# A change to a kernel

A Trainium2 kernel in raw Bass. Each change is traced through the code before it is run; then its result is given, and at the end why.

## The inputs

From the reference program:

~~~python
kernel_name = 'mk_hybrid_d1_jaxref_r4_e9aa7d'
~~~

The reference program's inputs, by name, type and shape:

~~~text
L0_attn_a_x: float32 [8, 512, 256]
L0_attn_a_w_qkv: float32 [256, 3072]
L0_attn_a_w_conv: float32 [16, 1, 13, 1]
L0_attn_a_w_fc: float32 [1024, 256]
L0_attn_a_b_fc: float32 [256]
L0_attn_b_Wq: float32 [256, 256]
L0_attn_b_Wk: float32 [256, 256]
L0_attn_b_Wv: float32 [256, 256]
L0_attn_b_Wo: float32 [256, 256]
L0_ffn_v_first: float32 [4, 512, 256]
L0_ffn_capital_shares: float32 [3]
L0_ffn_ln1_w: float32 [256]
L0_ffn_ln1_b: float32 [256]
L0_ffn_ln2_w: float32 [256]
L0_ffn_ln2_b: float32 [256]
L0_ffn_Wr: float32 [256, 256]
L0_ffn_Wv: float32 [256, 256]
L0_ffn_Wo: float32 [256, 256]
L0_ffn_Ws: float32 [256, 256]
L0_ffn_K_rwkv: float32 [2, 256, 1024]
L0_ffn_V_rwkv: float32 [2, 1024, 256]
L0_ffn_conf_rwkv: float32 [2, 256]
L0_ffn_W1: float32 [256, 256]
L0_ffn_W2: float32 [256, 256]
L0_ffn_W3: float32 [256, 256]
L0_ffn_conf_trans: float32 [256]
L0_ffn_w_diff: float32 [256]
L0_ffn_W_aff: float32 [256, 3]
L0_ffn_W_bridge: float32 [256, 256]
~~~

## The kernel

This version passes the check below. Parts that the changes do not touch are left out, as marked.

~~~python
from contextlib import ExitStack
import concourse.bass as bass
import numpy as np
from concourse import mybir
from concourse.alu_op_type import AluOpType as ALU
F32 = mybir.dt.float32
F32R = mybir.dt.float32r
BF16 = mybir.dt.bfloat16
ACT = mybir.ActivationFunctionType
AX_X = mybir.AxisListType.X
MAX_ALL = bass.bass_isa.ReduceOp.max
P = 128
B, T, C = 8, 512, 256
TT = T // P
# ... lines 15 to 17 left out
HA, DA, M = 16, 64, 64
LG = T // M
NP = HA // 2
# ... lines 21 to 29 left out
HT = HID // P
# ... lines 31 to 35 left out
        self.data = [ctx.enter_context(nc.psum_tensor(f"bank{b}", [P, T], F32)) for b in range(8)]
# ... lines 37 to 42 left out
        self.before = list(banks.used)
# ... lines 44 to 71 left out
class Core:
    def __init__(self, nc, ctx):
# ... lines 74 to 76 left out
        self.ident = ctx.enter_context(nc.sbuf_tensor("ident", [P, P], F32))
# ... lines 78 to 80 left out
        self.last, self.signals = None, Signals(nc)
# ... lines 82 to 84 left out
        self.last, self.signals = self.signals, Signals(self.nc)
    def clear_last(self, eng):
# ... lines 87 to 89 left out
        for first, end in zip(starts, ends):
            eng.sem_clear(range(first, end))
def sbuf(nc, ctx, name, shape, dtype=F32):
    return ctx.enter_context(nc.sbuf_tensor(name, shape, dtype))
HALVES = 2
BATCHES_H = B // HALVES
LANDMARKS_H = BATCHES_H * M
PROJ = NP
GP = NP // 2
GROUPS = NP // GP
def landmarks(core, la, dram):
    nc, banks, x = core.nc, core.banks, core.x
    with ExitStack() as ctx:
        sem = core.signals.sem
        buf = lambda name, shape: sbuf(nc, ctx, name, shape)
# ... lines 105 to 109 left out
        neg_max, row_sum, row_rcp = (buf(n, [P, B, NP]) for n in ("lm_neg_max", "lm_row_sum", "lm_row_rcp"))
# ... lines 111 to 143 left out
        with nc.Block() as block:
            @block.sync
            def _(sp):
# ... lines 147 to 149 left out
                def store_landmarks(half):
                    for i in range(PROJ - len(homes["proj"]), PROJ):
                        sp.wait_ge(*read("proj", half, i))
                    for b in range(half * BATCHES_H, (half + 1) * BATCHES_H):
                        for src, dst in ((ql, la.ql), (kl, la.kl)):
                            sp.dma_start(dst[b].rearrange("p (j m) -> p j m", m=M), src[:, :, b * M:(b + 1) * M]).then_inc(
# ... lines 156 to 172 left out
                sp.dma_start(core.ident[:], dram["ident"]).then_inc(core.ident_loaded, 16)
# ... lines 174 to 188 left out
            def _(act):
# ... lines 190 to 196 left out
                def take_sums(b):
                    act.wait_ge(*full("pool", b))
                    nc.scalar.activation(xsum[:, :, b * M:(b + 1) * M], fl.data("pool", b)[:, 0:CT * M].rearrange("p (k m) -> p k m", k=CT),
                                         ACT.Copy).then_inc(fl.released("pool", b), 1)
                def project(half, i):
                    act.wait_ge(*full("proj", half, i))
                    dst, scale = (ql, DA ** -0.5 / LG) if i < PROJ // 2 else (kl, 1.0 / LG)
                    j = 2 * i % NP
                    nc.scalar.activation(dst[:, j:j + 2, half * LANDMARKS_H:(half + 1) * LANDMARKS_H],
                                         fl.data("proj", half, i)[:].rearrange("p (j m) -> p j m", j=2), ACT.Copy, scale=scale).then_inc(
# ... lines 207 to 210 left out
                def take_turned(b):
# ... lines 212 to 214 left out
                    nc.scalar.activation(aT_of(b), grid(fl.data("aT", b)), ACT.Copy).then_inc(fl.released("aT", b), 1)
# ... lines 216 to 231 left out
                nc.scalar.activation(la.wv[0][:].rearrange("p k n -> p (k n)"), wv_raw, ACT.Copy).then_inc(s["wv_hi"], 1)
# ... lines 233 to 277 left out
            def _(dve):
# ... lines 279 to 286 left out
                def shift(b):
                    dve.wait_ge(*full("sim", b))
                    v.tensor_reduce(neg_max[:, b], grid(fl.data("sim", b)), AX_X, ALU.max, negate=True).then_inc(s["max_done"], 1)
                    dve.wait_ge(s["max_done"], b + 1)
                    v.tensor_tensor(a[:, b], grid(fl.data("sim", b)), spread(neg_max[:, b]), ALU.add).then_inc(fl.released("sim", b), 1)
                def rows(b):
                    dve.wait_ge(s["exp_done"], b + 1)
                    v.tensor_reduce(row_sum[:, b], a[:, b], AX_X, ALU.add).then_inc(s["sum_done"], 1)
# ... lines 295 to 298 left out
                def columns(b):
                    dve.wait_ge(*read("aT", b))
                    v.tensor_reduce(la.sums[:, 1, b], aT_of(b), AX_X, ALU.add).then_inc(s["columns_summed"], 1)
                for half in range(2):
                    first = half * BATCHES_H
                    for b in range(first, first + BATCHES_H):
                        shift(b)
                        if b > first:
                            rows(b - 1)
                    rows(first + BATCHES_H - 1)
# ... lines 309 to 385 left out
class AttentionA:
# ... lines 387 to 401 left out
        self.a_in, self.at = sbuf(nc, ctx, "a_in", [P, NP, M]), sbuf(nc, ctx, "at", [P, NP, M])
        self.loaded, self.loads = signals.sem("weights_a_loaded"), 0
        self.landmarks_loaded, self.a_loaded = signals.sem("a_landmarks_loaded"), signals.sem("a_a_loaded")
    def load(self, eng, dram):
        rows = lambda ap: ap.rearrange("(j p) c -> p j c", p=P)
        for dst, src in (
# ... lines 408 to 410 left out
            eng.dma_start(dst[:], src).then_inc(self.loaded, 16)
            self.loads += 16
    def load_landmarks(self, eng, n):
        for src, dst in ((self.kl, self.kl_diag), (self.ql, self.ql_diag)):
            for h in (slice(0, M), slice(M, 2 * M)):
                eng.dma_start(dst[h, :, h], src[bass.ds(n, 1), h, :].rearrange("b p (j m) -> (b p) j m", m=M)).then_inc(
                    self.landmarks_loaded, 16)
    def load_a(self, eng, n):
        for src, dst in ((self.a, self.a_in), (self.aT, self.at)):
            eng.dma_start(dst[:].rearrange("p j m -> p (j m)"), src[bass.ds(n, 1), :, :].rearrange("b p c -> (b p) c")).then_inc(
# ... lines 421 to 425 left out
def layer_a(core, la, dram):
# ... lines 427 to 429 left out
    with ExitStack() as ctx:
        sem = core.signals.sem
        buf = lambda name, shape: sbuf(nc, ctx, name, shape)
        stats, mv, rstd = buf("a_stats", [P, TT, 6]), buf("a_mv", [P, TT, 2]), buf("a_rstd", [P, TT])
        xn, wv, v, kl_diag, ql_diag, p_diag, avT_diag, i7, i15, i13, a_in, at = (
            la.xn, la.wv, la.v, la.kl_diag, la.ql_diag, la.p_diag, la.avT_diag, la.i7, la.i15, la.i13, la.a_in, la.at)
# ... lines 436 to 469 left out
        fills = Fills(banks, [(n, i % 4) for i, n in enumerate(order)] + [(("av3", 0), 4), (("av3", 1), 5), (("y", 0), 4), (("y", 1), 5)], B)
# ... lines 471 to 479 left out
        part_at = {name: i for i, name in enumerate(parts_of)}
# ... lines 481 to 489 left out
        with nc.Block() as block:
# ... lines 491 to 502 left out
            def _(dve):
# ... lines 504 to 519 left out
                def shift1(it, f):
# ... lines 521 to 523 left out
                    nc.vector.tensor_reduce(neg_max1[:, f], scores, AX_X, ALU.max, negate=True).then_inc(s["max1_done"], 1)
# ... lines 525 to 527 left out
                def sums1(it, f):
                    t, half = f % TT, f // TT
                    dve.wait_ge(s["exp1_done"], it * 2 * TT + f + 1)
                    nc.vector.tensor_reduce(sum1[:, f], heads(probs1[:, t, half * 512:(half + 1) * 512]), AX_X, ALU.add).then_inc(
# ... lines 532 to 534 left out
                def max3(it, j):
                    dve.wait_ge(*fills.full(it, "s3", j))
                    nc.vector.tensor_reduce(neg_max3[:, j:j + 1], fills.data("s3", j)[:], AX_X, ALU.max, negate=True).then_inc(
# ... lines 538 to 547 left out
                def step(fl, it, i):
# ... lines 549 to 554 left out
                    for g in range(GROUPS):
# ... lines 556 to 559 left out
                        elif name[0] == "u":
# ... lines 561 to 565 left out
                        elif name in (("wz", RESTORE), ("wz", ITERS - 1)):
# ... lines 567 to 576 left out
                def batch(it, last, mark):
# ... lines 578 to 583 left out
                    for m, name in enumerate(("u", "g")):
# ... lines 585 to 625 left out
                for side in range(2):
                    nc.vector.tensor_reduce(top[:, side:side + 1], la.sums[:, side].rearrange("p b j -> p (b j)"), AX_X, ALU.max).then_inc(
# ... lines 628 to 658 left out
            def _(act):
                def copy(it, dst, name):
                    act.wait_ge(*fills.full(it, *name))
                    nc.scalar.activation(dst, fills.data(*name)[:], ACT.Copy).then_inc(fills.released(*name), 1)
                def first_part(it, *name):
                    act.wait_ge(*fills.full(it, *name))
                    nc.scalar.activation(parts_of[name][0], fills.data(*name)[:], ACT.Copy).then_inc(s["hi_done"], 1)
# ... lines 666 to 670 left out
                def exp3(it, j):
                    act.wait_ge(s["max3_done"], it * NP + j + 1)
                    nc.scalar.activation(e3[:, j % 2], fills.data("s3", j)[:], ACT.Exp, bias=neg_max3[:, j:j + 1],
                                         accum_out=sum3[:, j:j + 1]).then_inc(fills.released("s3", j), 1)
                def step(fl, it, i):
                    name = INVERSE_STEPS[i]
                    for g in range(GROUPS):
# ... lines 678 to 680 left out
                        if name[0] == "wz" and name[1] == ITERS - 1:
                            nc.scalar.activation(group(inverse, g), double(fl, *name, g)[:, :, 1, :], ACT.Copy).then_inc(
                                fl.released(*name, g), 1)
                        elif name == ("wz", RESTORE):
                            nc.scalar.activation(z[:, g], double(fl, *name, g)[:, :, 0, :], ACT.Copy)
                            nc.scalar.activation(wz[:, g, :, 1, :], double(fl, *name, g)[:, :, 1, :], ACT.Copy).then_inc(
                                fl.released(*name, g), 1)
                        else:
                            if name[0] == "wz":
                                done = nc.scalar.activation(wz[:, g], double(fl, *name, g), ACT.Copy)
                            else:
                                done = nc.scalar.activation(wz[:, g, :, 0, :], single(fl, *name, g), ACT.Copy,
                                                            scale=la.inv_bound[:, 0:1] if name[0] == "w0" else 1.0)
                            done.then_inc(fl.released(*name, g), 1)
                def batch(it, last, mark):
# ... lines 696 to 699 left out
                    for m, name in enumerate(("u", "g")):
# ... lines 701 to 731 left out
                    for h in halves:
                        done = nc.scalar.activation(avT_diag[h, :, h], heads(fills.data("avT")[:])[h], ACT.Copy)
# ... lines 734 to 741 left out
            def _(pe):
# ... lines 743 to 748 left out
                def from_xn(it, name, t, weight):
                    data = begin(it, *name)
                    for n, (k, a, b) in enumerate(steps):
# ... lines 752 to 756 left out
                def values(it, half, mark):
                    for t in range(TT):
# ... lines 759 to 765 left out
                        elif t % 2 == 0:
                            mark(13 + t // 2)
                def scores3(it, j):
                    data = begin(it, "s3", j)
                    for n, (k, a, b) in enumerate(steps):
                        last = nc.tensor.matmul(data[:], g[a][:, k, j * P:(j + 1) * P], xnT[b][:, k, :], start=n == 0, stop=n == len(steps) - 1)
                    last.then_inc(fills.filled("s3", j), 1)
                def turn3(it, j):
                    pe.wait_ge(*fills.read(it, "s3", j))
                    data = begin(it, "e3T", j)
                    for t in range(TT):
                        last = nc.tensor.transpose(data[:, t * P:(t + 1) * P], e3[:, j % 2, t * P:(t + 1) * P], core.ident[:])
                    last.then_inc(fills.filled("e3T", j), 1)
                def values3(it, j):
# ... lines 780 to 786 left out
                    for t in range(TT):
                        for hh in range(2):
                            last = nc.tensor.matmul(
                                data[hh * M:(hh + 1) * M, jj * M:(jj + 1) * M], e3T[:, j % 2, t * P + hh * M:t * P + (hh + 1) * M],
                                v[:, t, (2 * jj + hh) * DA:(2 * jj + hh + 1) * DA], start=t == 0, stop=t == TT - 1,
                                skip_group_check=True)
# ... lines 793 to 799 left out
                def step(fl, it, i):
                    name = INVERSE_STEPS[i]
                    for g in range(GROUPS):
# ... lines 803 to 810 left out
                        elif name[0] == "t":
                            last = products(data, wz[:, g, :, 0, :], t1[:, g])
                        elif name[0] == "u":
                            last = products(data, wz[:, g, :, 0, :], t3[:, g])
                        elif name[0] == "w":
# ... lines 816 to 828 left out
                def convolve(it, j):
                    data = begin(it, "c", j)
                    for t in range(TT):
                        lo, hi = max(0, t * P - PAD), min(T, (t + 1) * P + PAD)
                        off = lo - (t * P - PAD)
                        for hh in range(2):
                            h = 2 * j + hh
                            last = nc.tensor.matmul(
                                data[hh * M:(hh + 1) * M, lo:hi], probs1[:, t, h * M:(h + 1) * M],
                                la.band[:, h, off:off + hi - lo], start=t == 0, stop=t == TT - 1, skip_group_check=True)
                    last.then_inc(fills.filled("c", j), 1)
                def batch(it, last, mark):
# ... lines 841 to 843 left out
                    for k in range(CT):
                        data = begin(it, "xT", k)
                        for t in range(TT):
                            last = nc.tensor.transpose(data[:, t * P:(t + 1) * P], xn[:, t, k * P:(k + 1) * P], core.ident[:])
# ... lines 848 to 900 left out
                    for j in range(1, NP + 1):
# ... lines 902 to 909 left out
                        for t in range(TT):
                            for n, (a, b) in enumerate(PASSES):
                                last = nc.tensor.matmul(
                                    fills.data("y", t // 2)[:, t % 2 * C:(t % 2 + 1) * C], conv[a][:, (j - 1) % CONV_RING, t * P:(t + 1) * P],
                                    fc[b][:, j - 1, :], start=j == 1 and t % 2 == 0 and n == 0, stop=j == NP and n == 2,
                                    skip_group_check=True)
# ... lines 916 to 919 left out
ROWS = RT * P
TILES = B * T // ROWS + 1
# ... lines 922 to 931 left out
RAW_RING = 3
# ... lines 933 to 962 left out
def router(core, ff, moe, ctx, dram, x_out):
    nc, banks, x = core.nc, core.banks, core.x
    run, prepares = ff.run, ff.run == 0
    buf = lambda name, shape, dtype=F32: sbuf(nc, ctx, f"{name}_{run}", shape, dtype)
# ... lines 967 to 973 left out
        buf(n, [P, TT]) for n in ("f_var1", "f_part", "f_part2", "f_var2", "f_rstd2", "f_var3", "f_rstd3"))
# ... lines 975 to 998 left out
    names = ("stats_done", "mv_done", "norm_steps", "xn_done", "xq_done", "xT_hi", "gate_done", "gate2_done", "g_hi", "g_lo", "x1_added",
             "stats2_done", "mv2_done", "norm2_steps", "hq_done", "hT_hi", "t_hi", "t_lo", "route_steps", "sig_done", "x_steps",
             "position_done", "counted", "consts_done", "empty_done", "offsets_done", "flags_done", "w_hi_done", "w_lo_done", "biased", "k_ready", "last_t_lo")
# ... lines 1002 to 1010 left out
    piece_at = {name: n for n, name in enumerate(pieces)}
# ... lines 1012 to 1020 left out
    for n, (name, _, _) in enumerate(parts):
# ... lines 1022 to 1029 left out
        src = raw[piece_at[name] % RAW_RING]
# ... lines 1031 to 1042 left out
    for j in range(B + 1):
# ... lines 1044 to 1051 left out
        elif j == B:
# ... lines 1053 to 1062 left out
    fl = Fills(banks, [(name, n % 8) for n, name in enumerate(order)])
    full, free, read = (lambda *n: fl.full(0, *n)), (lambda *n: fl.free(0, *n)), (lambda *n: fl.read(0, *n))
    with nc.Block() as block:
        @block.sync
        def _(sp):
# ... lines 1068 to 1070 left out
            def load_raw(n):
# ... lines 1072 to 1077 left out
                dst = raw[n % RAW_RING]
                if name[0] == "K":
                    src = dram["K_rwkv"][name[1], name[2] * P:(name[2] + 1) * P, :]
                    dst = dst[:]
                elif name[0] == "V":
                    src = by_rows(dram["V_rwkv"][name[1], name[2] * HID // 2:(name[2] + 1) * HID // 2, :])
                    dst = dst[:].rearrange("p (k n) -> p k n", k=HT // 2)
                else:
                    src = by_rows(dram[name])
                    dst = dst[:, 0:CT * C].rearrange("p (k n) -> p k n", k=CT)
                sp.dma_start(dst, src).then_inc(raw_loaded[n % RAW_RING], 16)
# ... lines 1089 to 1093 left out
            if prepares:
                for n, name in enumerate(("ln1_w", "ln1_b", "ln2_w", "ln2_b")):
# ... lines 1096 to 1098 left out
                for dst, name in ((wsT, "WsT"), (w2, "W2"), (raw_router[:], "router")):
                    sp.dma_start(dst, by_rows(dram[name])).then_inc(small_loaded, 16)
                load_raw(2)
            else:
                def fetch(name):
                    for part, dst in enumerate(square[name]):
                        sp.dma_start(flat_sq(dst), moe.square[name][part]).then_inc(back[name], 16)
# ... lines 1106 to 1111 left out
            for dst, name in ((raw_tri, "tri"), (ids, "ids"), (starts, "starts")):
                sp.dma_start(dst[:], dram[name]).then_inc(consts_loaded, 16)
# ... lines 1114 to 1156 left out
        def _(dve):
# ... lines 1158 to 1195 left out
            def route(n):
# ... lines 1197 to 1210 left out
                after(v.tensor_reduce(top[:], bids[:], AX_X, ALU.max))
# ... lines 1212 to 1217 left out
                after(v.tensor_reduce(wc[:], conf[:], AX_X, ALU.add))
# ... lines 1219 to 1227 left out
            def place(n):
                ready(full("rank", n), (s["position_done"], n * 5 + 4))
                nc.vector.tensor_tensor(position[:, n], fl.data("rank", n)[:, 0:TT], down_by[:], ALU.subtract).then_inc(s["position_done"], 1)
                nc.vector.tensor_reduce(up_count[:], up[:], AX_X, ALU.add).then_inc(s["counted"], 1)
# ... lines 1232 to 1246 left out
            def constants():
                ready((consts_loaded, CONSTS))
                for dst, src, value in ((tri, raw_tri, 0.0), (ones, raw_tri, 1.0)):
                    if value:
                        done = nc.vector.tensor_scalar(dst[:], src[:], 0.0, value, ALU.mult, ALU.add)
                    else:
                        done = nc.vector.tensor_copy(dst[:], src[:])
                    done.then_inc(s["consts_done"], 1)
                nc.vector.memset(earlier[:], 0.0).then_inc(s["consts_done"], 1)
# ... lines 1256 to 1293 left out
            if prepares:
# ... lines 1295 to 1297 left out
                for k in range(CT):
                    nc.vector.tensor_scalar(offsets[:, k, :], core.ident[:], 0.0, norm_of(3, k), ALU.mult, ALU.add).then_inc(
                        s["offsets_done"], 1)
            turned_lo(0)
            for j in range(B + 1):
# ... lines 1303 to 1333 left out
                elif j == B:
# ... lines 1335 to 1356 left out
        def _(pool):
# ... lines 1358 to 1407 left out
            for j in range(B + 1):
# ... lines 1409 to 1421 left out
                elif j < B:
# ... lines 1423 to 1431 left out
        def _(act):
            def first_part(name, dst, done):
                act.wait_ge(*full(*name))
                nc.scalar.activation(dst, fl.data(*name)[:], ACT.Copy).then_inc(s[done], 1)
            def gated(name, dst, bias_name, done):
                for k in range(CT):
                    act.wait_ge(*full(*name, k))
                    nc.scalar.activation(dst[:, k], fl.data(*name, k)[:], ACT.Sigmoid, bias=bias_of(bias_name, k)).then_inc(
# ... lines 1440 to 1442 left out
            def prepare(j):
                for part_name in PREPARED.get(j, []):
# ... lines 1445 to 1447 left out
                    elif name != "WsW2":
                        act.wait_ge(raw_loaded[piece_at[name] % RAW_RING], 16 * (piece_at[name] // RAW_RING + 1))
                    src, (hi, _), scale = section(*part_name)
                    nc.scalar.activation(hi, src, ACT.Copy, scale=scale).then_inc(s["w_hi_done"], 1)
            def take(name, dst, at, size):
                act.wait_ge(*full(name))
                return nc.scalar.activation(dst, fl.data(name)[:, at:at + size], ACT.Copy)
# ... lines 1455 to 1471 left out
            for j in range(B + 1):
                m = j - 1
                if j < B:
# ... lines 1475 to 1477 left out
                    for k in range(CT):
                        act.wait_ge(*read("v", j, k))
                        nc.scalar.activation(gT[0][:, k], g[:, k], ACT.Copy).then_inc(s["g_hi"], 1)
# ... lines 1481 to 1483 left out
                if prepares:
                    if j == 0:
                        act.wait_ge(*full("product"))
                        nc.scalar.activation(product[:].rearrange("p k n -> p (k n)"), fl.data("product")[:], ACT.Copy).then_inc(
# ... lines 1488 to 1497 left out
                def turned_logits():
                    act.wait_ge(*full("route", m))
                    nc.scalar.activation(logitsT[0:8, :], fl.data("route", m)[0:8, :], ACT.Copy).then_inc(fl.released("route", m), 1)
# ... lines 1501 to 1503 left out
                def third():
                    for k in range(CT):
                        act.wait_ge(*read("u", m, k))
                        nc.scalar.activation(tT[0][:, k], gt[:, k], ACT.Copy).then_inc(s["t_hi"], 1)
# ... lines 1508 to 1522 left out
                if prepares and j in (2, 3):
                    act.wait_ge(*full("kb", j - 2))
                    nc.scalar.activation(ff.k_bias[j - 2][:], fl.data("kb", j - 2)[:, 0:HT], ACT.Copy).then_inc(fl.released("kb", j - 2), 1)
# ... lines 1526 to 1528 left out
        def _(pe):
# ... lines 1530 to 1533 left out
            def weights(name):
# ... lines 1535 to 1538 left out
            def to_features(name, weight, src, outs=range(CT)):
                for o in outs:
                    data = begin(*name, o)
                    for n, (k, a, b) in enumerate(steps):
# ... lines 1543 to 1545 left out
            def to_tokens(name, src, weight):
                for bank in range(2):
                    data = begin(*name, bank)
                    for t in (2 * bank, 2 * bank + 1):
                        for n, (k, a, b) in enumerate(steps):
# ... lines 1551 to 1553 left out
            def turn(name, src):
                for k in range(CT):
                    data = begin(*name, k)
                    for t in range(TT):
                        last = nc.tensor.transpose(data[:, t * P:(t + 1) * P], src(t, k), core.ident[:])
                    last.then_inc(fl.filled(*name, k), 1)
            def biases(name, piece, norm, column, outs, first, ends):
                pe.wait_ge(raw_loaded[piece_at[piece] % RAW_RING], 16 * (piece_at[piece] // RAW_RING + 1))
                for o, k, at in outs:
                    last = nc.tensor.matmul(fl.data(*name)[:, column + o:column + o + 1], raw[piece_at[piece] % RAW_RING][:, at:at + P],
                                            norm_of(norm, k), start=first and (o, k) == outs[0][0:2], stop=ends, skip_group_check=True)
# ... lines 1565 to 1575 left out
            for j in range(B + 1):
                m = j - 1
                if j < B:
                    for k in range(CT):
                        pe.wait_ge(*read("xT", j, k))
                    if j == 0:
                        weights("Wr")
                    to_features(("r", j), "Wr", xT)
                    if j == 0:
                        weights("Wv")
                    to_features(("v", j), "Wv", xT)
                if prepares and j == 0:
# ... lines 1588 to 1597 left out
                    for k in range(CT):
                        nc.tensor.matmul(data[:, 8:16], offsets[:, k, :], raw_router[:, k, :], start=False, stop=False, skip_group_check=True)
                    pe.wait_ge(*read("product"))
                    for o in range(CT):
                        for k in range(CT):
                            last = nc.tensor.matmul(data[:, 4 + o:5 + o], product[:, k, o * P:(o + 1) * P], norm_of(1, k), start=False,
                                                    stop=k == CT - 1, skip_group_check=True)
# ... lines 1605 to 1608 left out
                def route():
                    for k in range(CT):
                        pe.wait_ge(*read("hT", m, k))
                    if m == 0:
                        weights("router")
                    data = begin("route", m)
                    for n, (k, a, b) in enumerate(steps):
                        last = nc.tensor.matmul(data[0:8, :], router_w[a][:, k, :], hT[b][:, k], start=n == 0, stop=n == len(steps) - 1)
                    last.then_inc(fl.filled("route", m), 1)
                def turn_logits():
                    pe.wait_ge(*read("route", m))
                    data = begin("routeT", m)
                    for t in range(TT):
                        last = nc.tensor.transpose(data[:, t * 8:(t + 1) * 8], logitsT[0:8, t * P:(t + 1) * P], core.ident[0:8, 0:8])
                    last.then_inc(fl.filled("routeT", m), 1)
                def attention():
                    if j == 0:
                        weights("Wo")
                    pe.wait_ge(s["g_lo"], (j + 1) * CT)
                    to_tokens(("att", j), gT, "Wo")
                def third():
                    if m == 0:
                        weights("W3")
                    pe.wait_ge(*((s["last_t_lo"], CT) if j == B else (s["t_lo"], (m + 1) * CT)))
                    to_tokens(("w3", m), tT, "W3")
                def rank():
                    pe.wait_ge(s["counted"], m * 3 + 1)
                    data = begin("rank", m)
                    if m == 0:
                        pe.wait_ge(s["consts_done"], 3)
                    nc.tensor.matmul(data[:, 0:TT], tri[:], up[:], start=True, stop=False, skip_group_check=True)
                    for t in range(1, TT):
                        nc.tensor.matmul(data[:, t:TT], ones[:], up[:, t - 1:t].to_broadcast([P, TT - t]), start=False, stop=False,
                                         skip_group_check=True)
                    last = nc.tensor.matmul(data[:, 0:TT], ones[:], earlier[:].to_broadcast([P, TT]), start=False, stop=True,
                                            skip_group_check=True)
# ... lines 1645 to 1653 left out
                elif j == B:
# ... lines 1655 to 1660 left out
                else:
                    if j == 0:
                        weights("WsW2")
                    to_features(("s", j), "WsW2", xT)
                    if m >= 0:
                        route()
                        if m == 0:
                            weights("W1")
# ... lines 1669 to 1686 left out
def experts(core, ff, moe, ctx, x_out):
    nc, banks = core.nc, core.banks
    run = ff.run
    buf = lambda name, shape, dtype=F32: sbuf(nc, ctx, f"{name}_{run}", shape, dtype)
# ... lines 1691 to 1715 left out
    with nc.Block() as block:
# ... lines 1717 to 1790 left out
        def _(act):
            def turned_hi(i):
                act.wait_ge(*full("hT", i))
                nc.scalar.activation(flat(hT[0][:, i % 2]), fl.data("hT", i)[:], ACT.Copy).then_inc(s["hT_hi"], 1)
# ... lines 1795 to 1813 left out
        def _(pe):
# ... lines 1815 to 1818 left out
            def turn(i):
                pe.wait_ge(rows_loaded[i % 2], 16 * (i // 2 + 1))
                data = begin("hT", i)
                for k in range(CT):
                    for t in range(RT):
                        last = nc.tensor.transpose(data[:, k * ROWS + t * P:k * ROWS + (t + 1) * P], rows[:, i % 2, t, k * P:(k + 1) * P],
                                                   core.ident[:])
                last.then_inc(fl.filled("hT", i), 1)
            def hidden(q):
# ... lines 1828 to 1833 left out
                for half in range(2):
                    for n, (k, a, b) in enumerate(steps):
# ... lines 1836 to 1839 left out
            def second(q, expert):
# ... lines 1841 to 1844 left out
                for half in range(2):
                    chunk = 2 * c + half
                    values = [w[:, bass.ds(expert, 1), chunk, :].rearrange("p e c -> p (e c)") for w in ff.v]
                    for t in range(RT):
                        for n, (a, b) in enumerate(PASSES):
                            last = nc.tensor.matmul(fl.data("e", i)[:, t * C:(t + 1) * C], h2[a][:, q % SQ_RING, half, t * P:(t + 1) * P],
                                                    values[b], start=chunk == 0 and n == 0 and t == 0, stop=chunk == HT - 1 and n == 2,
                                                    skip_group_check=True)
# ... lines 1853 to 1866 left out
                second(q, expert)
                if c == 0 and i + 1 < TILES:
                    turn(i + 1)
NQUADS = HB // QUAD
PAIRS_B = HB // 2
PAIRS_H = PAIRS_B // 2
HEADS_H = HB // 2
PAIRS_ALL = B * PAIRS_B
# ... lines 1875 to 1880 stand in the diff
LEAD = 7
FRONT = {"stats": -15, "xn": -14, "xT": -13, "qk": (-12, -11, -8, -7), "v": (-7, -6), "max": (-2, 2)}
BACK = {"att": 11, "out": (12, 15)}
FIRST_SLOT, SLOTS = FRONT["stats"], PAIRS_ALL + PAIRS_B + 1
UNITS = (((0, 3, 0),), ((0, 2, P), (0, 0, 0)), ((1, 3, 0),), ((1, 2, P), (1, 0, 0)), ((0, 1, 0), (1, 1, 2 * P)))
def layer_b(core, moe, dram):
    nc, banks, x = core.nc, core.banks, core.x
    with ExitStack() as ctx:
        sem = core.signals.sem
# ... lines 1890 to 1897 stand in the diff
        parts = [buf(f"b_part{c}", [P, 2, T], BF16) for c in range(3)]
        stacked = [[buf(f"b_{side}_stacked{b}", [P, HEADS_H, T], BF16) for b in range(STACK_BUFS)] for side in ("q", "k")]
        neg_max, rest = buf("b_neg_max", [P, 2, TT, HEADS_H]), buf("b_max_rest", [P, TT, HEADS_H])
        max_parts, max_rows = buf("b_max_parts", [P, 2, TT, MAX_PARTS, HEADS_H], BF16), buf("b_max_rows", [P, 2, T], BF16)
        one_rows = buf("b_one_rows", [P, T], BF16)
        v = buf("b_v", [P, 2, TT, HB, 2 * DB])
        probsT = buf("b_probsT", [P, PROBS_RING, len(UNITS), T])
        oT = buf("b_oT", [P, T])
# ... lines 1906 to 1908 left out
        names = ("loaded", "consts_done", "ones_done", "rows_done", "rows_stored", "rows_loaded", "stats_done", "mv_done", "var_done", "rstd_done", "xn_done", "turn_done", "rot_done",
# ... lines 1910 to 1916 left out
        SPLITS, ROWS = 5, slice(0, MAX_PARTS * HEADS_H)
# ... lines 1918 to 1922 left out
        def steps_at(slot, offsets):
            return [(n, i) for i, offset in enumerate(offsets) for n in [batch_at(slot, offset)] if n is not None]
# ... lines 1925 to 1946 left out
        for slot in range(FIRST_SLOT, SLOTS):
            for u in range(len(UNITS)):
# ... lines 1949 to 1963 left out
        last_unit = len(UNITS) - 1
        with nc.Block() as block:
            @block.sync
            def _(sp):
# ... lines 1968 to 1970 left out
                def spread(n, step):
# ... lines 1972 to 1977 left out
                    if half >= STACK_BUFS and side == 0:
                        sp.wait_ge(*full("st", (half - STACK_BUFS + 1) * PAIRS_H - 1, last_unit))
                    sp.wait_ge(s["parts_stored"], (at - 1) * 48)
                    for row, c in enumerate((Q_PARTS, K_PARTS_B)[side]):
# ... lines 1982 to 1985 left out
                for dst, name in ((wq, "WqT"), (wk, "WkT"), (wv, "WvT"), (wo, "WoT")):
                    sp.dma_start(dst[:], dram[name].rearrange("(k p) n -> p k n", p=P)).then_inc(s["loaded"], 16)
                for dst, name in ((cos, "cos"), (sin, "sin"), (raw_masks, "masks")):
                    sp.dma_start(dst[:], dram[name]).then_inc(s["loaded"], 16)
# ... lines 1990 to 1998 left out
                for side in range(2):
                    for row, c in enumerate((Q_PARTS, K_PARTS_B)[side]):
# ... lines 2001 to 2019 left out
            def _(dve):
# ... lines 2021 to 2037 left out
                def swap(n, step):
# ... lines 2039 to 2042 left out
                    elif at >= 2:
# ... lines 2044 to 2051 left out
                    ready((s["keys_turned"], 1))
                    v_.tensor_tensor(rotated[:, 1], rotated[:, 1], swapped[:, 1], ALU.add).then_inc(s["keys_rotated"], 1)
                    ready((s["hi_done"], 2))
                    v_.tensor_tensor(rotated[:, 1], rotated[:, 1], parts[0][:, 1], ALU.subtract).then_inc(s["keys_rest"], 1)
                    ready((s["mid_done"], 2))
                    v_.tensor_tensor(parts[2][:, 1], rotated[:, 1], parts[1][:, 1], ALU.subtract).then_inc(s["keys_split"], 1)
                def maximum(pair, u):
                    half = half_of(pair)
                    if u == 0 and pair % PAIRS_H == 0 and half >= 2:
# ... lines 2061 to 2073 stand in the diff
                    ready(full("o", quad))
                    if q == 0 and n:
                        ready(full("attT", n - 1, CT - 1))
                    if quad:
                        ready((s["att_done"], quad))
                    o = fl.data("o", quad)[:].rearrange("p (t h d) -> p t h d", t=TT, h=QUAD)
                    nc.vector.reciprocal(rcp[:], o[:, :, :, DB]).then_inc(s["rcp_done"], 1)
                    ready((s["rcp_done"], quad + 1))
# ... lines 2082 to 2091 left out
                for slot in range(FIRST_SLOT, SLOTS):
# ... lines 2093 to 2097 left out
                    for u in range(len(UNITS)):
# ... lines 2099 to 2114 left out
            def _(pool):
# ... lines 2116 to 2136 left out
                def split_max(n, f):
                    half = n * 2 + f
                    src, out = neg_max[:, half % 2], lambda c: max_parts[:, half % 2, :, c, :]
# ... lines 2140 to 2145 left out
                    for u in range(last_unit + 1):
# ... lines 2147 to 2168 left out
            def _(act):
                def copy(dst, name, size=T):
                    act.wait_ge(*full(*name))
                    return nc.scalar.activation(dst, fl.data(*name)[:, 0:size], ACT.Copy).then_inc(fl.released(*name), 1)
# ... lines 2173 to 2179 left out
                def high(n, step):
# ... lines 2181 to 2184 left out
                    elif at >= 4:
                        act.wait_ge(s["parts_stored"], (at - 3) * 48)
                    nc.scalar.activation(parts[0][:, at % 2], rotated[:, at % 2], ACT.Copy).then_inc(s["hi_done"], 1)
                def middle(n, step):
                    at = n * 4 + step
                    act.wait_ge(*((s["keys_rest"], 1) if (n, step) == FIRST_KEYS else (s["rest_done"], by_pool(at))))
                    nc.scalar.activation(parts[1][:, at % 2], rotated[:, at % 2], ACT.Copy).then_inc(s["mid_done"], 1)
                def take(name):
# ... lines 2193 to 2197 left out
                    if kind == "v":
# ... lines 2199 to 2202 left out
                        for t in range(2):
                            done = nc.scalar.activation(v[:, n % 2, 2 * k + t, :, 0:DB],
                                                        fl.data(*name)[:, t * C:(t + 1) * C].rearrange("p (h d) -> p h d", d=DB), ACT.Copy)
                        done.then_inc(fl.released(*name), 1)
                    if kind == "max":
# ... lines 2208 to 2211 left out
                        nc.scalar.activation(max_rows[ROWS, half % 2], fl.data(*name)[ROWS, :], ACT.Copy).then_inc(fl.released(*name), 1)
# ... lines 2213 to 2216 left out
                            act.wait_ge(*full("out", n - 1, 1))
                        copy(attT[:, name[2]], name)
                def return_max(n, f):
                    half = n * 2 + f
                    b = half % STACK_BUFS
                    if half >= STACK_BUFS:
                        act.wait_ge(*full("st", (half - STACK_BUFS + 1) * PAIRS_H - 1, last_unit))
                    act.wait_ge(s["max_stored"], 16 * (half + 1))
# ... lines 2225 to 2232 stand in the diff
                            exponentials(slot, u)
                        if u == 0:
                            for n, f in steps_at(slot - 1, FRONT["max"]):
                                return_max(n, f)
                        if u == 1:
                            for n, step in steps_at(slot - 1, FRONT["qk"]):
                                high(n, step)
                        if u == 2:
# ... lines 2241 to 2251 left out
                        take(name)
            @block.tensor
            def _(pe):
                def begin(*name):
                    pe.wait_ge(*free(*name))
                    return fl.data(*name)
                def scores(pair, u, turned):
                    name = ("st" if turned else "s", pair, u)
# ... lines 2260 to 2285 stand in the diff
                    if kind == "xT":
                        pe.wait_ge(s["xn_done"], (n + 1) * TT)
                    if kind == "attT":
                        pe.wait_ge(s["att_done"], (n + 1) * NQUADS)
                    if kind in ("qk", "v"):
                        for k in range(CT):
                            pe.wait_ge(*read("xT", n, k))
                    if kind == "out":
# ... lines 2294 to 2300 left out
                    if kind in ("xT", "attT"):
                        src, k = (xn if kind == "xT" else att), name[2]
                        for t in range(TT):
                            last = nc.tensor.transpose(data[:, t * P:(t + 1) * P], src[:, t, k * P:(k + 1) * P], core.ident[:])
# ... lines 2305 to 2314 left out
                    if kind == "max":
                        for t in range(TT):
                            last = nc.tensor.matmul(data[0:MAX_PARTS * HEADS_H, t * P:(t + 1) * P],
                                                    max_parts[:, (n * 2 + name[2]) % 2, t].rearrange("p c h -> p (c h)"), ident16[:], start=True,
                                                    stop=True)
                    if kind == "o":
                        for t in range(TT):
                            last = nc.tensor.transpose(data[:, t * P:(t + 1) * P], oT[:, t * P:(t + 1) * P], core.ident[:])
                    last.then_inc(fl.filled(*name), 1)
                def products(quad, tiles):
                    n, q = divmod(quad, NQUADS)
                    if 0 in tiles:
                        for k in range(CT):
                            pe.wait_ge(*read("v", n, k))
                        pe.wait_ge(*read("st", quad * 2 + 1, last_unit))
                        begin("pv", quad)
                    data = fl.data("pv", quad)
                    for kt in tiles:
                        size = T - kt * P
                        for i in range(QUAD):
                            pair, e = quad * 2 + i // 2, i % 2
                            u, at = {0: (2 * e, 0), 1: (2 * e + 1, P), 2: (4, 2 * P * e), 3: (2 * e + 1, 0)}[kt]
                            last = nc.tensor.matmul(data[i * 32:(i + 1) * 32, kt * P:], v[:, n % 2, kt, q * QUAD + i, :],
                                                    probsT[:, pair % PROBS_RING, u, at:at + size], start=kt == 0, stop=kt == TT - 1,
                                                    skip_group_check=True)
# ... lines 2340 to 2342 left out
                pe.wait_ge(s["consts_done"], CONSTS)
                for slot in range(FIRST_SLOT, SLOTS):
                    for u in range(len(UNITS)):
# ... lines 2346 to 2369 left out
        core = Core(nc, ctx)
# ... lines 2371 to 2381 left out
def shape_constants():
    ident = np.eye(P, dtype=np.float32)
    centre = np.zeros((P, BAND), np.float32)
    centre[np.arange(P), np.arange(P) + PAD] = 1
    feature = np.arange(P) % DB
    frequency = np.float32(1) / np.float32(10000) ** (np.arange(0, DB, 2, dtype=np.float32) / np.float32(DB))
    angle = np.arange(T, dtype=np.float32)[None, :] * frequency[feature // 2][:, None]
    sign = np.where(feature % 2 == 0, np.float32(-1), np.float32(1))[:, None]
    above = np.where(np.arange(P)[None, :] > np.arange(P)[:, None], np.float32(-1e30), np.float32(0))
    return {
        "ident": ident,
        "i64": np.concatenate([np.eye(M, dtype=np.float32)] * 2),
        "tri": np.triu(np.ones((P, P), np.float32), 1),
        "ids": np.arange(T, dtype=np.float32).reshape(TT, P).T,
        "starts": np.tile(np.arange(TILES, dtype=np.float32) * ROWS, (P, 1)),
        "band_centre": centre,
# ... lines 2398 to 2404 stand in the diff
    for p in range(P):
        out[p, :, p:p + TAPS] = taps[:, ::-1]
    return out.reshape(P, HA * BAND)
def kernel(**inputs):
    import concourse.bacc as bacc
    from concourse.bass_utils import run_bass_kernel_spmd
    a = {n[len("L0_attn_a_"):]: np.asarray(v) for n, v in inputs.items() if n.startswith("L0_attn_a_")}
    b = {n[len("L0_attn_b_"):]: np.asarray(v) for n, v in inputs.items() if n.startswith("L0_attn_b_")}
    f = {n[len("L0_ffn_"):]: np.asarray(v) for n, v in inputs.items() if n.startswith("L0_ffn_")}
    by_partition = lambda v: v.reshape(CT, P).T
    router = np.concatenate(
        [f["conf_rwkv"].T, f["conf_trans"][:, None], f["w_diff"][:, None], f["W_aff"], np.zeros((C, 1), np.float32)], axis=1)
# ... lines 2417 to 2427 left out
    for name, array in arrays.items():
        staged[f"in_{name}_dram"] = np.ascontiguousarray(array)
# ... lines 2430 to 2434 left out
~~~

## The check

Each version is built for the chip and then run in the instruction-level simulator with its race detector on. The run must end, and the outputs must be finite and agree with the reference within bounds. A version can fail by a data race, a semaphore race, a deadlock, NaN or inf, wrong values, a read of memory that it has not written, or a refusal by the build. The simulator fills memory that was never written with NaN and refuses most reads of bytes that still belong to an earlier tile.

## Change 1, to the kernel above

~~~diff
--- before.py
+++ after.py
@@ -1875,6 +1875,7 @@
 Q_PARTS, K_PARTS_B = (0, 0, 1, 1, 0, 2), (0, 1, 0, 1, 2, 0)
 STACK = len(Q_PARTS) * DB
 MAX_PARTS = 3
+LARGEST = 3e38
 STACK_BUFS = 4
 PROBS_RING = 4
 FIRST_KEYS = (0, 1)
@@ -1890,8 +1891,8 @@
         buf = lambda name, shape, dtype=F32: sbuf(nc, ctx, name, shape, dtype)
         wq, wk, wv, wo = (buf(n, [P, CT, C]) for n in ("wq_b", "wk_b", "wv_b", "wo_b"))
         cos, sin = buf("cos", [P, T]), buf("sin", [P, T])
-        raw_masks = buf("b_raw_masks", [P, 4 * P])
-        ident16, masks = buf("ident16", [P, P], BF16), buf("masks16", [P, 2, 2 * P], BF16)
+        raw_masks = buf("b_raw_masks", [P, (TT + 2) * P])
+        ident16, masks = buf("ident16", [P, P], BF16), buf("masks16", [P, 2 * P], BF16)
         stats, mv, var1, rstd = buf("b_stats", [P, TT, 6]), buf("b_mv", [P, TT, 2]), buf("b_var", [P, TT]), buf("b_rstd", [P, TT])
         xn, xnT = buf("b_xn", [P, TT, C]), buf("b_xnT", [P, CT, T])
         rotated, swapped = buf("b_rotated", [P, 2, T]), buf("b_swapped", [P, 2, T])
@@ -2061,13 +2062,10 @@
                         ready((s["max_split"], (half - 1) * SPLITS))
                     ready(full("s", pair, u))
                     data, head = fl.data("s", pair, u), pair % PAIRS_H * 2
-                    if u == last_unit:
-                        last = nc.vector.tensor_reduce(neg_max[:, half % 2, 1, head:head + 2], data[:].rearrange("p (h n) -> p h n", h=2), AX_X,
-                                                       ALU.max, negate=True)
-                    else:
-                        for e, t, at in UNITS[u]:
-                            last = nc.vector.tensor_reduce(neg_max[:, half % 2, t, head + e:head + e + 1], data[:, at:at + (t + 1) * P], AX_X,
-                                                           ALU.max, negate=True)
+                    for e, t, at in UNITS[u]:
+                        size = (t + 1) * P
+                        last = nc.vector.tensor_tensor_reduce(data[:, at:at + size], data[:, at:at + size], raw_masks[:, T - size:T], -1.0, LARGEST,
+                                                              ALU.add, ALU.min, accum_out=neg_max[:, half % 2, t, head + e:head + e + 1])
                     last.then_inc(fl.released("s", pair, u), 1)
                 def divide(quad):
                     n, q = divmod(quad, NQUADS)
@@ -2225,8 +2223,8 @@
                     act.dma_start(stacked[0][b][STACK:STACK + MAX_PARTS, :, :],
                                   max_out[half].rearrange("(c h) t -> c h t", h=HEADS_H)).then_inc(max_loaded[b], 16)
                 act.wait_ge(s["loaded"], LOADS)
-                for dst, src in ((ident16[:], core.ident), (masks[:].rearrange("p a n -> p (a n)"), raw_masks)):
-                    nc.scalar.activation(dst, src[:], ACT.Copy).then_inc(s["consts_done"], 1)
+                for dst, src in ((ident16, core.ident[:]), (masks, raw_masks[:, T:])):
+                    nc.scalar.activation(dst[:], src, ACT.Copy).then_inc(s["consts_done"], 1)
                 for slot in range(FIRST_SLOT, SLOTS):
                     for u in range(len(UNITS)):
                         if turned_at(slot) is not None:
@@ -2260,26 +2258,20 @@
                     b, head = half_of(pair) % STACK_BUFS, pair % PAIRS_H * 2
                     rows = slice(0, STACK + MAX_PARTS) if turned else slice(0, STACK)
                     data = begin(*name)
-                    mask = masks[:, int(turned)]
-                    if u == last_unit:
-                        at = 0 if turned else P
-                        region = data[:].rearrange("p (h n) -> p h n", h=2)[:, :, at:at + P]
-                        nc.tensor.matmul(region, ident16[:], mask.rearrange("p (h n) -> p h n", h=2), start=True, stop=False,
-                                         skip_group_check=True)
-                    elif len(UNITS[u]) == 1:
-                        at = 0 if turned else 3 * P
-                        nc.tensor.matmul(data[:, at:at + P], ident16[:], mask[:, 0:P], start=True, stop=False, skip_group_check=True)
-                    else:
-                        region = data[:, 0:2 * P] if turned else data[:].rearrange("p (h n) -> p h n", h=4)[:, 0:4:3, :]
-                        src = mask if turned else mask.rearrange("p (h n) -> p h n", h=2)
+                    if turned:
+                        if u == last_unit:
+                            region, src = data[:].rearrange("p (h n) -> p h n", h=2)[:, :, 0:P], masks[:].rearrange("p (h n) -> p h n", h=2)
+                        else:
+                            n = len(UNITS[u]) * P
+                            region, src = data[:, 0:n], masks[:, 0:n]
                         nc.tensor.matmul(region, ident16[:], src, start=True, stop=False, skip_group_check=True)
-                    for e, t, at in UNITS[u]:
+                    for n, (e, t, at) in enumerate(UNITS[u]):
                         size = (t + 1) * P
                         q, k = stacked[0][b][rows, head + e], stacked[1][b][rows, head + e]
                         tile, first = ((TT - 1 - t) * P, (TT - 1 - t) * P) if turned else (t * P, 0)
                         weights, moving = (k, q) if turned else (q, k)
-                        last = nc.tensor.matmul(data[:, at:at + size], weights[:, tile:tile + P], moving[:, first:first + size], start=False,
-                                                stop=True, skip_group_check=True)
+                        last = nc.tensor.matmul(data[:, at:at + size], weights[:, tile:tile + P], moving[:, first:first + size],
+                                                start=not turned and n == 0, stop=True, skip_group_check=True)
                     last.then_inc(fl.filled(*name), 1)
                 def misc(name):
                     kind, n = name[0], name[1]
@@ -2398,7 +2390,7 @@
         "pool": np.repeat(np.eye(P // LG, dtype=np.float32), LG, axis=0),
         "cos": np.cos(angle).astype(np.float32),
         "sin": (np.sin(angle) * sign).astype(np.float32),
-        "masks": np.concatenate([above, above, above.T, above.T], axis=1),
+        "masks": np.concatenate([np.zeros((P, T - P), np.float32), above, above.T, above.T], axis=1),
     }
 def bands(taps):
     out = np.zeros((P, HA, BAND), np.float32)
~~~

### Trace

1. The hunks, in order.
- Constants: `LARGEST = 3e38` is added.
- Buffers: `b_raw_masks` grows from [P, 4*P] to [P, (TT+2)*P] = [128, 768] fp32; `masks16` shrinks from [P, 2, 2P] to [P, 2P] bf16.
- `maximum` on the Vector engine: `tensor_reduce` becomes one `tensor_tensor_reduce` per (e, t, at). It writes back into the PSUM bank, with in1 `raw_masks[:, T - size:T]`, scale -1.0, initial `LARGEST`, ops add and min, and `accum_out` into `neg_max`.
- Scalar engine constants: `masks` is now copied from `raw_masks[:, T:]`.
- Tensor engine `scores`: the mask matmul remains only for `turned`; for plain scores the first matmul has `start=True`.
- Host: "masks" becomes [zeros (P, 384), above, above.T, above.T].

2. Shapes. TT = 512/128 = 4, so `raw_masks` is 128 x 768. The host array is 384 + 128 + 128 + 128 = 768 columns. The DMA `sp.dma_start(dst[:], dram[name])` fits if the DRAM tensor takes the array's shape; the declaration is in left-out lines. `raw_masks[:, T:]` is columns 512..767, 256 wide, and equals `masks` [P, 256]. `ident16` [P, P] from `core.ident[:]` matches. SBUF grows by 1024 bytes and shrinks by 512 per partition, a net 512 bytes; the total cannot be formed.

3. Mask contents. `above[p, c]` is -1e30 where c > p. For the plain scores, the partition is the query row and the column is the key, so key > query must be masked: `above`. Columns 384..511 hold `above`. For t, size = (t+1)*128 and `raw_masks[:, 512 - size:512]` ends with `above` on the last 128 columns, with zeros before. At t = 0 it is columns 384..511; at t = 3 it is columns 0..511. The diagonal tile of query tile t is keys t*128.., the last 128 columns of the region, so the mask lies right. For turned, `above.T` twice, the same as the old `masks[:, 1]`.

4. Turned regions. u = 0 and 2: one member, n = 128, `data[:, 0:128]`, as the old at = 0. u = 1 and 3: n = 256, `data[:, 0:256]`, as before; the members are (0,2,128) at 128..511 and (0,0,0) at 0..127. Turned tile for t=2 is key tile 1, with its diagonal at its first 128 columns, 128..255; t=0 has 0..127. Both are covered. u = 4: members at 0 and 256, each diagonal first, region [:, :, 0:128]; src is [P, 2, 128]. All agree.
The name `n` in the turned branch is then rebound by `enumerate`; `last` is bound by the loop. No later use of `n` in `scores`.

5. Plain accumulation flags. u = 1: first member at 128, size 384, `start=True`. The Trainium skill's PSUM page says that first_mm clears the bits of the whole 2 KiB bank on the written quadrants and overwrites its own elements. The second member at 0, size 128, has start False: its bits are clear, so it overwrites. u = 4: first at 0, size 256, start; second at 256, size 256, start False, bits clear, overwrites. u = 0: size 512, start True. No column is left to stale data. `skip_group_check=True` stays. Output is 128 partitions, so all quadrants are cleared.

6. The reduction's meaning. Does `tensor_tensor_reduce(out, in0, in1, scale, scalar, op0, op1, accum_out)` compute out = (in0 op0 in1) * scale, with accum = reduce by op1 from scalar? With scale -1.0 and initial 3e38, out = -(score + mask) and accum = min(3e38, -(s + m)) = -max(s + m), the wanted `neg_max`. Masked entries become +1e30, below 3e38, finite. The operand order out, in0, in1, scale, scalar, op0, op1, accum_out is consistent with this reading. No page gives the builder's signature; the values passed are coherent with it.

7. Is the operand placing legal? in0 is PSUM, in1 is SBUF `raw_masks`: at most one PSUM tensor input, as the skill's PSUM page demands. Output is fp32 in PSUM, 4-byte. In place with equal patterns of element size 4: each element is written at the address it was read from. With a PSUM operand and two tensors, no 2-port mode. Start partitions are all 0. The accumulator output is [P, 1] fp32 into SBUF.

8. Who uses the bank after? `last.then_inc(fl.released("s", pair, u), 1)` comes on the last instruction of the unit. The next writer of the bank waits through `begin`: `pe.wait_ge(*free(*name))`. For u = 1 two instructions run; the first has no increment. Does the first instruction's completion follow from the second's increment? The old form had the same two-instruction shape, and the Trainium skill's PSUM page states the Vector queue is strict FIFO. The two write disjoint columns (128..511, 0..127) and disjoint `neg_max` elements. No read after write between them. The accumulator write is, by the Vector page, a second internal instruction; the semaphore update belongs to the instruction as a whole.

9. Does anything else read the plain score bank after the maximum? The turned scores have their own names "st", and `exponentials` reads those, as `probsT` and the wait `full("st", ...)` indicate. The "s" bank is overwritten afterwards by matmuls, perhaps: a next plain unit with start=True, a misc fill, or a turned one whose first matmul has start=True. "pv" with start on kt == 0 over `kt * P:` = all 512 columns. Overwriting the bank is harmless.

10. The new read: `raw_masks` on the Vector engine in `maximum`. Its writer is the SP DMA incrementing `s["loaded"]` by 16. Before the change only the Scalar engine read it, after `act.wait_ge(s["loaded"], LOADS)`. Does the Vector engine wait? The printed lines of `maximum` wait on `max_split` and `full("s", pair, u)`. The latter is raised by the Tensor engine, which ran `pe.wait_ge(s["consts_done"], CONSTS)` before its slot loop, and `consts_done` is raised by the Scalar engine after its `LOADS` wait. The chain is DMA -> loaded -> act -> consts_done -> pe -> filled -> dve. Each link is a semaphore, so the order is transitive and the race is closed. CONSTS counts two increments from the act loop, still two.
The mask no longer feeds plain matmuls, but that wait remains.

11. Is `raw_masks` rewritten or aliased? It is a separate `buf`, loaded once; no line reuses it.

12. `neg_max` hazards. Writers wait on `max_split` for reuse, unchanged. Indexing for u = 4: t = 1, head + 0 and head + 1, as before. Coverage: for each e, t = 3, 2, 0, 1, complete. The consumer `split_max` on Pool waits through lines left out, by the pair's release or another count; `last` keeps its increment.

13. Numerical change. Before, the mask went through bf16 into the PSUM sum with -1e30; now fp32 mask is added after, so unmasked entries add 0. The max is the same except for rounding in accumulation: 0 + s against s. The max feeds three bf16 parts; identical. Row 0 of tile 0 has one unmasked entry, so the max is finite.
If the builder applied scale before op0, -(s) + m would reduce by min to -1e30 and fail; the author's choice of -1.0 with min and +3e38 implies the scale is after op0.

14. Build: the Trainium skill does not say whether `tensor_tensor_reduce` is held to further rules; fp32 throughout leaves no low-precision accumulation. `divide` and others are untouched.

15. Weighing: every shape, flag and order closes. The riskiest new access is the Vector read of `raw_masks`, closed by `pe.wait_ge(s["consts_done"], CONSTS)` behind `act.wait_ge(s["loaded"], LOADS)`. What remains is the semantics of the new instruction. The forecast is a pass.

Verdict before the run: it passes the check (chance of passing: 77 in 100).

### Result

The version passed the check. It also gave the right result on a Trainium2 chip.

## Why change 1 passed

A near version failed with a data race:

~~~text
RaceCondition: Single-core race (core 0)
WRITE(b_masked) without proper synchronization with prior op WRITE(b_masked) which is DVE instruction #1908, but this WRITE is only synchronized with DVE instructions through #1903.
[cut]
~~~

From that version to this one:

~~~diff
--- before.py
+++ after.py
@@ -1894,5 +1894,4 @@
         raw_masks = buf("b_raw_masks", [P, (TT + 2) * P])
         ident16, masks = buf("ident16", [P, P], BF16), buf("masks16", [P, 2 * P], BF16)
-        masked = buf("b_masked", [P, T], BF16)
         stats, mv, var1, rstd = buf("b_stats", [P, TT, 6]), buf("b_mv", [P, TT, 2]), buf("b_var", [P, TT]), buf("b_rstd", [P, TT])
         xn, xnT = buf("b_xn", [P, TT, C]), buf("b_xnT", [P, CT, T])
@@ -2066,5 +2065,5 @@
                     for e, t, at in UNITS[u]:
                         size = (t + 1) * P
-                        last = nc.vector.tensor_tensor_reduce(masked[:, 0:size], data[:, at:at + size], raw_masks[:, T - size:T], -1.0, LARGEST,
+                        last = nc.vector.tensor_tensor_reduce(data[:, at:at + size], data[:, at:at + size], raw_masks[:, T - size:T], -1.0, LARGEST,
                                                               ALU.add, ALU.min, accum_out=neg_max[:, half % 2, t, head + e:head + e + 1])
                     last.then_inc(fl.released("s", pair, u), 1)
~~~

The easiest place to break is the full-size output that `tensor_tensor_reduce` must write besides its `accum_out`. Here it goes back into `data[:, at:at + size]`, the region just read. Within one unit the regions are disjoint: for the two-member units 128..511 and 0..127, for the last unit 0..255 and 256..511. So no two instructions between semaphores write the same bytes. Across units, `ready(full("s", pair, u))` orders the Vector engine after the matmuls that refill the bank, and these wait in `begin` on `free`, fed by `fl.released("s", pair, u)`.

The near version sent every output to `masked[:, 0:size]`, one shared scratch. Consecutive instructions then overlap from column 0, and no printed wait between them covers the earlier write: inside a unit there is none, and across units `ready(full("s", pair, u))` waits for a fill by the Tensor engine. The message reports WRITE(b_masked) against a WRITE(b_masked) by DVE instruction #1908, while synchronization reached only #1903. The later writer is not named; likely it is the second `tensor_tensor_reduce` of a unit or the first of the next. That these overlapping same-engine writes need synchronization comes from the message.

The new in1 is ordered by a chain: `act.wait_ge(s["loaded"], LOADS)`, `consts_done`, `pe.wait_ge(s["consts_done"], CONSTS)`, then the fill. Dropping the mask matmul is safe because `start=not turned and n == 0` clears the bank's bits, so later members overwrite.

The trace in hindsight. The forecast was right. Step 8 decided it: the members write "disjoint columns (128..511, 0..127)" and the release guards the bank; step 10 closed the new read of `raw_masks`. Step 8 also leaned on strict FIFO for the release, and the message's "through #1903" fits an increment that covers the earlier instructions of its engine. Between overlapping writes the message shows that same-engine order is not enough; there the disjointness carries the case. Step 9 goes beyond the printed code in "a next plain unit with start=True, a misc fill, or a turned one": which names share a bank is in left-out lines. Step 6 took the instruction's semantics from coherence of the operands; the result settles scale after add, and it fits min from `LARGEST`. Step 2 rested on the left-out DRAM declaration and step 12 on left-out waits of `split_max`; the pass settles both for this run.

To carry over. When a reduction is replaced by an instruction that also writes a full-size output, check that output for overlap with the neighbouring instructions' outputs on the same engine. Regions that are disjoint within a unit and guarded by the bank's release need no extra wait; a shared scratch does.
